# A change to a kernel

A Trainium2 kernel in raw Bass. Each change is traced through the code before it is run; then its result is given, and at the end why.

## The inputs

From the reference program:

~~~python
kernel_name = 'mk_conv_preact_d2_conv_nhwc256_r4_9e721c'
~~~

The reference program's inputs, by name, type and shape:

~~~text
x: float32 [8, 32, 32, 64]
L0_conv_wg: float32 [3, 3, 64]
L0_conv_wg1: float32 [3, 3, 64]
L0_conv_g_gamma: float32 [64]
L0_conv_g_beta: float32 [64]
L0_conv_g_mean: float32 [64]
L0_conv_g_var: float32 [64]
L0_conv_g1_gamma: float32 [64]
L0_conv_g1_beta: float32 [64]
L0_conv_g1_mean: float32 [64]
L0_conv_g1_var: float32 [64]
L0_conv_out_gamma: float32 [64]
L0_conv_out_beta: float32 [64]
L0_conv_out_mean: float32 [64]
L0_conv_out_var: float32 [64]
L1_conv_w_offset: float32 [3, 3, 64, 27]
L1_conv_b_offset: float32 [27]
L1_conv_filt: float32 [64, 64, 3, 3]
~~~

## The kernel

This version passes the check below. Parts that the changes do not touch are left out, as marked.

~~~python
import concourse.bass as bass
from concourse import mybir
from contextlib import ExitStack
import numpy as np
B, H, W, C = 8, 32, 32, 64
P = 128
IMGS = P // H
TILES = B // IMGS
WC = W * C
GROUP_SIZE = 2
GROUPS = C // GROUP_SIZE
K2 = 9
OFFS = 3 * K2
DT, BN_EPS, GN_EPS = 0.2, 0.001, 1e-05
STEPS = 5
# ... lines 16 to 20 left out
BANK = 512
NBANK = WC // BANK
# ... lines 23 to 40 stand in the diff
def build_program(nc, x_in, taps_in, offw_in, filt_in, bn_in, offb_in, const_in, out_dram):
    f32, i32, u32 = mybir.dt.float32, mybir.dt.int32, mybir.dt.uint32
# ... lines 43 to 45 left out
    with ExitStack() as ctx:
        def sb(name, shape, dt=f32):
            return ctx.enter_context(nc.sbuf_tensor(name, shape, dt))
        def psum(name, shape):
            return ctx.enter_context(nc.psum_tensor(name, shape, f32))
        def sem(name):
            return ctx.enter_context(nc.semaphore(name))
        const = sb("const", [P, C_ALL])
        eye = const[:, C_EYE:C_EYE + P]
# ... lines 55 to 66 stand in the diff
        bn_shift = sb("bn_shift", [P, 3, C])
        x1 = [sb(f"x1_{t}", [P, WC]) for t in range(TILES)]
        h_pad = [sb(f"h_pad{i}", [P, W + 2, C + 2]) for i in range(2)]
        scratch = sb("scratch", [P, (W + 2) * (C + 2)])
        xn_flat = scratch[:, 0:WC]
        gx_pad = scratch[:, :].rearrange("p (w c) -> p w c", c=C + 2)
# ... lines 73 to 75 left out
        xT = (shared[:, 0:WC], xT_mid[:, :], shared[:, WC:2 * WC])
        arr = [sb(f"arr{i}", [P, WC]) for i in range(7)]
        prod = shared[:, 0:SLOTS * BANK].rearrange("p (s n) -> p s n", n=BANK)
# ... lines 79 to 82 left out
        grstd = sb("grstd", [P, GROUPS])
        gtmp = sb("gtmp", [P, GROUPS])
        one = sb("one", [P, 1])
        pos_int = sb("pos_int", [P, W * 2 * K2], i32)
        corner_w = sb("corner_w", [P, TILES, W, K2 * 4])
# ... lines 88 to 97 stand in the diff
        s_const, s_taps, s_offw, s_filt, s_bn, s_offb = (
            sem(n) for n in ("const_in", "taps_in", "offw_in", "filt_in", "bn_in", "offb_in"))
# ... lines 100 to 114 left out
        s_bank = sem("bank_full")
        s_act = sem("bank_emptied_by_act")
# ... lines 117 to 122 stand in the diff
        s_prod = sem("product_ready")
        s_summed = sem("product_summed")
        s_hhalo = sem("h_halo_ready")
        s_xn2 = sem("xn2_ready")
        s_mask = sem("mask_ready")
# ... lines 128 to 137 stand in the diff
        s_v = sem("vector_step")
        s_a = sem("scalar_step")
        block = ctx.enter_context(nc.Block())
        def flat(a):
            return a.rearrange("p w c -> p (w c)")
        def wc(a):
# ... lines 144 to 162 stand in the diff
            for g in range(GATHER_GROUPS):
                stage(1, g)
                if g == GATHER_GROUPS - 1:
# ... lines 166 to 169 left out
        def _(sp):
            sp.dma_start(x1[0][:, :], x_in[0:P, :]).then_inc(s_x[0], 16)
            sp.dma_start(const[:, :], const_in).then_inc(s_const, 16)
            sp.dma_start(bn[:, :, :, :].rearrange("p a b c -> p (a b c)"),
# ... lines 174 to 182 stand in the diff
            for b in range(B):
                sp.dma_start(table[b * TY * TX:(b + 1) * TY * TX, :].rearrange("(y x) e -> y x e", y=TY),
                             corner_w[0:TY, :, :, :].rearrange("p t w k -> p (t w k)")[:, 0:ENTRY]
                             .unsqueeze(1).to_broadcast([TY, TX, ENTRY])).then_inc(s_cleared, 16)
            sp.wait_ge(s_cleared, 16 * B)
            for t in range(TILES):
                sp.wait_ge(s_xn2, t + 1)
                for i in range(IMGS):
                    rows = scratch[i * H:(i + 1) * H, 0:(W + 1) * C].rearrange("p (w c) -> p w c", c=C)
                    pairs = bass.AP(tensor=rows.tensor, offset=rows.offset,
                                    ap=[list(rows.ap[0]), [C, W + 1], [1, 2 * C]])
                    for half in range(2):
                        sp.dma_start(table_y[t * IMGS + i, LO - half:LO - half + H, 1:W + 2,
                                             half * 2 * C:(half + 1) * 2 * C], pairs).then_inc(s_table, 16)
            for t in range(TILES):
                with sp.Fori(0, GATHER_GROUPS, 1) as g:
                    sp.wait_ge(s_x2, g + (t * GATHER_GROUPS + 1))
                    sp.dma_start(out_dram[t * P:(t + 1) * P, bass.ds(g * (COLS * C), COLS * C)],
                                 x1[t][:, bass.ds(g * (COLS * C), COLS * C)]).then_inc(s_store, 16)
            sp.wait_ge(s_store, 16 * TILES * GATHER_GROUPS)
# ... lines 203 to 218 stand in the diff
                                    in_offset=bass.IndirectOffsetOnAxis(ap=index_now[:, half, j, k:k + 1], axis=0),
                                ).then_inc(s_pixels[j], 16)
        @block.vector
        def _(dve):
            steps = [0]
            def seq(ins):
                steps[0] += 1
                ins.then_inc(s_v, 1)
                dve.wait_ge(s_v, steps[0])
# ... lines 228 to 237 left out
            def group_norm(k, src, dst, square, ready):
                dve.tensor_reduce(rsum[:, :], src.rearrange("p w c -> p c w"), AX.X, ALU.add).then_inc(s_rsum, 1)
# ... lines 240 to 242 left out
                dve.tensor_tensor(grouped(dst), grouped(src), per_group(gmean), ALU.subtract).then_inc(s_centred, 1)
# ... lines 244 to 252 left out
                dve.tensor_tensor(grouped(dst), grouped(dst), per_group(grstd), ALU.mult).then_inc(ready, 1)
            def parameters():
                dve.wait_ge(s_bn, 16)
                gamma, beta, mean, var = (bn[:, i, :, :] for i in range(4))
                dve.tensor_scalar(var, var, BN_EPS, None, ALU.add).then_inc(s_bn_ve, 1)
# ... lines 258 to 267 left out
                seq(dve.tensor_tensor(cells, same_c.unsqueeze(1).to_broadcast([P, 24, C]),
                                      taps[:, :, :, :].rearrange("p a b g -> p (a b g)").unsqueeze(2)
                                      .to_broadcast([P, 24, C]), ALU.mult))
                rows = conv_w[:, :, :, :].rearrange("p a b c -> p (a b) c")
                dve.tensor_tensor(rows, rows, bn_scale[:, 0:2, :].rearrange("p g c -> p (g c)").unsqueeze(1)
# ... lines 273 to 285 stand in the diff
            def diffusion(t):
                A, Bq = arr[2][:, :], arr[3][:, :]
                den, r = arr[0][:, :], arr[1][:, :]
                dve.wait_ge(s_grad2, 2 * t + 2)
# ... lines 290 to 297 stand in the diff
                dve.wait_ge(s_pq, t + 1)
                seq(dve.tensor_scalar(arr[1][:, :], arr[0][:, :], -1.0, 1.0, ALU.mult, ALU.add))
                seq(dve.scalar_tensor_tensor(wc(arr[5][:, :]), wc(arr[1][:, :]), 2.0 * DT, wc(xn_flat),
# ... lines 301 to 308 stand in the diff
                            dst[:, 1 + q * cols:1 + (q + 1) * cols, 1:C + 1], both[:, :, g, :],
                            bn_shift[:, g, :].unsqueeze(1).to_broadcast([P, cols, C]), ALU.add)
                        if g == 1:
# ... lines 312 to 329 stand in the diff
            def chunk_products(t, it, q):
                n = (t * STEPS + it) * NBANK + q
                h, h0 = h_pad[it % 2], h_pad[0 if it == 0 else (it + 1) % 2]
                c = (it + q) % NBANK
                a, b = c * CHUNK_W, (c + 1) * CHUNK_W
                flat_cols = slice(c * BANK, (c + 1) * BANK)
# ... lines 336 to 342 stand in the diff
                    dve.wait_ge(s_hhalo, (t * (STEPS - 1) + it - 1) * NBANK + (3 if q == 0 else 4))
                for j, (coef, w0, c0) in enumerate(((6, 1, 1), (2, 1, 0), (1, 1, 2), (3, 0, 1), (0, 2, 1))):
                    m = n * PRODS + j
                    if m >= SLOTS:
# ... lines 347 to 353 stand in the diff
                                      wc(arr[coef][:, :])[:, a:b, :],
                                      h[:, a + w0:b + w0, c0:c0 + C], ALU.mult).then_inc(s_prod, 1)
            def chunk_end(t, it, q):
# ... lines 357 to 365 stand in the diff
                    chunk_products(t, it, q)
                    if q:
                        chunk_end(t, it, q - 1)
                    elif it:
# ... lines 370 to 415 stand in the diff
                seq(dve.tensor_tensor(corner[:, :, :, 3], wk(bottom), dx, ALU.mult))
                seq(dve.tensor_tensor(corner[:, :, :, 2], wk(bottom), corner[:, :, :, 3], ALU.subtract))
                seq(dve.tensor_tensor(corner[:, :, :, 1], wk(top), dx, ALU.mult))
                seq(dve.tensor_tensor(corner[:, :, :, 0], wk(top), corner[:, :, :, 1], ALU.subtract))
            def stage(t, k):
# ... lines 421 to 427 stand in the diff
                    group_norm(2 * t, wc(x1[t][:, :]), wc(xn_flat), arr[0][:, :], s_xn)
                    if t == 0:
                        parameters()
                    sobel(t)
                elif k == 1:
# ... lines 433 to 438 left out
                elif k < N_STAGES - 1:
                    iteration(t, k - 3)
                else:
                    add_conv(t)
# ... lines 443 to 449 stand in the diff
                    col = big * COLS + j
                    px = pixels[:, j, :, :]
                    quads = px.rearrange("p k (q c) -> p (k q) c", c=C)
                    dve.wait_ge(s_pixels[j], big * (16 * K2) + 16 * K2)
# ... lines 454 to 471 stand in the diff
            interleave(stage, group, groups_loop)
        @block.scalar
        def _(act):
            steps = [0]
            def seq(ins):
                steps[0] += 1
                ins.then_inc(s_a, 1)
                act.wait_ge(s_a, steps[0])
            def norm(k, centred, square):
                act.wait_ge(s_centred, k + 1)
                act.activation(wc(square), centred, ACT.Square).then_inc(s_square, 1)
                act.wait_ge(s_ve, k + 1)
                act.activation(grstd[:, :], gvar[:, :], ACT.Sqrt).then_inc(s_sd, 1)
            def channel_halo(h, a, b):
                act.activation(h[:, a + 1:b + 1, 0:1], h[:, a + 1:b + 1, C:C + 1], ACT.Copy)
                return act.activation(h[:, a + 1:b + 1, C + 1:C + 2], h[:, a + 1:b + 1, 1:2], ACT.Copy)
# ... lines 488 to 509 stand in the diff
                    column_halo(h, False)
                channel_halo(h, c * CHUNK_W, (c + 1) * CHUNK_W).then_inc(s_hhalo, 1)
            def stage(t, k):
                if k == 0:
                    norm(2 * t, wc(xn_flat), arr[0][:, :])
# ... lines 515 to 536 stand in the diff
                    seq(act.activation(inner(h_pad[1]), inner(h_pad[1]), ACT.Relu))
                    channel_halo(h_pad[1], 0, W).then_inc(s_gates, 1)
                elif k < N_STAGES - 1:
                    it = k - 3
                    if it:
                        chunk_halo(t, it - 1, NBANK - 1)
                    if it < STEPS - 1:
                        for q in range(NBANK - 1):
# ... lines 545 to 564 stand in the diff
            interleave(stage, group, groups_loop)
        @block.tensor
        def _(pe):
            def group_sums(k):
                pe.wait_ge(s_rsum, k + 1)
# ... lines 570 to 642 stand in the diff
                if first:
# ... lines 644 to 662 stand in the diff
                    group(t, g)
            interleave(stage, group, groups_loop)
def constants():
    row = np.arange(P)
    h = row % H
# ... lines 668 to 673 stand in the diff
        first = m - h[m]
        below = h[m] + 1 if h[m] < H - 1 else H - 2
        above = h[m] - 1 if h[m] > 0 else 1
        c[first + below, C_DIFF + m] += 1
# ... lines 678 to 687 left out
    for t in range(TILES):
        c[:, C_ENT + t] = (t * IMGS + image) * TY * TX + LO * TX + LO
    return c
def by_parity(w):
    none = np.zeros_like(w[:, 0])
# ... lines 693 to 699 stand in the diff
           L1_conv_filt):
    import concourse.bacc as bacc
    from concourse.bass_utils import run_bass_kernel_spmd
    bn = np.stack([L0_conv_g_gamma, L0_conv_g1_gamma, L0_conv_out_gamma,
                   L0_conv_g_beta, L0_conv_g1_beta, L0_conv_out_beta,
                   L0_conv_g_mean, L0_conv_g1_mean, L0_conv_out_mean,
# ... lines 706 to 714 stand in the diff
    }
# ... lines 716 to 722 left out
~~~

## The check

Each version is built for the chip and then run in the instruction-level simulator with its race detector on. The run must end, and the outputs must be finite and agree with the reference within bounds. A version can fail by a data race, a semaphore race, a deadlock, NaN or inf, wrong values, a read of memory that it has not written, or a refusal by the build. The simulator fills memory that was never written with NaN and refuses most reads of bytes that still belong to an earlier tile.

## Change 1, to the kernel above

~~~diff
--- before.py
+++ after.py
@@ -23,18 +23,25 @@
 CHUNK_W = BANK // C
 PAIRS = W // 2
 PAIRS_BANK = PAIRS // NBANK
-N_U, N_V, N_T, N_CONV, N_PDE = 0, 4, 8, 12, 20
-N_T2 = N_PDE + STEPS * NBANK
-N_OFF = N_T2 + 4
-N_ALL = N_OFF + 4
-ACT_ALL = 16
-DVE_ALL = N_ALL - ACT_ALL
+PLAN = ([("turn", q, "act") for q in range(NBANK)] + [("diff", q, "act") for q in range(NBANK)]
+        + [("smooth", q, "act") for q in range(NBANK)] + [("conv", q, "dve") for q in range(2 * NBANK)]
+        + [("own", q, "dve") for q in range(NBANK)] + [("pde", q, "dve") for q in range(STEPS * NBANK)]
+        + [("turn2", q, "act") for q in range(NBANK)]
+        + [("off", 0, "act"), ("off", 1, "act"), ("offback", 0, "dve"), ("off", 2, "act"), ("offback", 1, "dve"),
+           ("off", 3, "act"), ("offback", 2, "dve"), ("offback", 3, "dve")])
+N_ALL = len(PLAN)
+AT = {(what, q): n for n, (what, q, _) in enumerate(PLAN)}
+QUARTERS = NBANK
+QCOLS = W // QUARTERS
+OFFP = 32
 COLS = 4
 GATHER_GROUPS = W // COLS
-PAIRED = (K2 + 1) // 2
+PARTS = 3
+PART = K2 // PARTS
+PART_SLOTS = 3
 PRODS = 5
 SLOTS = 6
-C_EYE, C_ONES, C_DIFF, C_SMOOTH, C_MASK, C_BASE = 0, 128, 256, 384, 512, 576
+C_EYE, C_ONES, C_DIFF, C_SMOOTH, C_MASK, C_NEG, C_BASE = 0, 128, 256, 384, 512, 576, 704
 C_ENT = C_BASE + W * 2 * K2
 C_ALL = C_ENT + TILES
 N_STAGES = 9
@@ -55,12 +62,13 @@
         ones_block = const[:, C_ONES:C_ONES + P]
         diff_h = const[:, C_DIFF:C_DIFF + P]
         smooth_h = const[:, C_SMOOTH:C_SMOOTH + P]
+        minus_eye = const[:, C_NEG:C_NEG + P]
         same_c = const[:, C_MASK:C_MASK + C]
         base_pos = const[:, C_BASE:C_ENT].rearrange("p (w o) -> p w o", o=2 * K2)
         taps = sb("taps", [P, 3, 4, 2])
         conv_w = sb("conv_w", [P, 3, 4, 2 * C])
-        off_w = sb("off_w", [P, 3, 4, OFFS])
-        filt = sb("filt", [P, PAIRED, C])
+        off_w = sb("off_w", [P, 3, 3, 2 * OFFP])
+        filt = sb("filt", [P, K2, C])
         off_b = sb("off_b", [P, OFFS])
         bn = sb("bn", [P, 4, 3, C])
         bn_scale = sb("bn_scale", [P, 3, C])
@@ -88,10 +96,9 @@
         index = sb("index", [P, TILES * W * K2], u32)
         index_now = sb("index_now", [P, 2, COLS, K2], u32)
         pixels = sb("pixels", [P, COLS, K2, ENTRY])
-        sampled = sb("sampled", [P, 2, K2 * C])
-        sampled_T = sb("sampled_T", [P, 2, PAIRED, P])
+        sampled_T = sb("sampled_T", [P, 2, K2 * P])
         acc = psum("acc", [P, NBANK, BANK])
-        turned = psum("turned", [P, 12, P])
+        turned = psum("turned", [P, PART_SLOTS, BANK])
         misc = psum("misc", [P, BANK])
         out_ps = misc[:, 0:COLS * C]
         stat_ps = misc[:, COLS * C:COLS * C + C]
@@ -117,6 +124,8 @@
         s_dve = sem("bank_emptied_by_dve")
         s_grad = sem("gradients_ready")
         s_grad2 = sem("squared_gradients_ready")
+        s_den = sem("denominator_ready")
+        s_seed = sem("reciprocal_seed_ready")
         s_pq = sem("p_plus_q_ready")
         s_c0 = sem("c0_ready")
         s_gates = sem("gates_ready")
@@ -128,10 +137,10 @@
         s_index = sem("index_ready")
         s_copied = sem("indices_copied")
         s_pixels = [sem(f"pixels_in{j}") for j in range(COLS)]
-        s_sampled = sem("sampled_ready")
-        s_turned = sem("sampled_turned")
+        s_halved = sem("halved_ready")
+        s_part = sem("part_turned")
         s_sT = sem("sampled_T_ready")
-        s_weighted = sem("weighted_and_halved")
+        s_weighted = sem("weighted")
         s_out = sem("column_filtered")
         s_x2 = sem("group_added")
         s_store = sem("stored")
@@ -144,19 +153,19 @@
             return a.rearrange("p (w c) -> p w c", c=C)
         def inner(a):
             return a[:, 1:W + 1, 1:C + 1]
-        def wait_bank_empty(pe, t, n):
-            m = t * N_ALL + n - NBANK
-            if m < 0:
-                return
-            tt, k = divmod(m, N_ALL)
-            if k < N_CONV:
-                pe.wait_ge(s_act, tt * ACT_ALL + k + 1)
-            elif N_T2 <= k < N_OFF:
-                pe.wait_ge(s_act, tt * ACT_ALL + N_CONV + k - N_T2 + 1)
-            elif k < N_T2:
-                pe.wait_ge(s_dve, tt * DVE_ALL + k - N_CONV + 1)
-            else:
-                pe.wait_ge(s_dve, tt * DVE_ALL + N_T2 - N_CONV + k - N_OFF + 1)
+        def emptied(t, what, q):
+            n = AT[what, q]
+            who = PLAN[n][2]
+            mine = [p[2] for p in PLAN].count(who)
+            return {"act": s_act, "dve": s_dve}[who], t * mine + [p[2] for p in PLAN[:n + 1]].count(who)
+        def full(t, what, q):
+            return t * N_ALL + AT[what, q] + 1
+        def bank(what, q):
+            return acc[:, AT[what, q] % NBANK, :]
+        def wait_bank_empty(pe, t, what, q):
+            m = t * N_ALL + AT[what, q] - NBANK
+            if m >= 0:
+                pe.wait_ge(*emptied(m // N_ALL, *PLAN[m % N_ALL][:2]))
         def interleave(stage, group, groups_loop):
             for k in range(N_STAGES):
                 stage(0, k)
@@ -174,9 +183,9 @@
                          bn_in.to_broadcast([P, 12 * C])).then_inc(s_bn, 16)
             sp.dma_start(taps[:, :, :, :].rearrange("p a b c -> p (a b c)"), taps_in).then_inc(s_taps, 16)
             sp.dma_start(off_w[:, :, :, :].rearrange("p a b c -> p (a b c)"), offw_in).then_inc(s_offw, 16)
-            sp.dma_start(filt[:, 0:PAIRED - 1, :],
-                         filt_in[0:(PAIRED - 1) * P, :].rearrange("(j p) f -> p j f", p=P)).then_inc(s_filt, 16)
-            sp.dma_start(filt[C:P, PAIRED - 1, :], filt_in[(PAIRED - 1) * P:K2 * C, :]).then_inc(s_filt, 16)
+            for half in range(2):
+                sp.dma_start(filt[half * C:(half + 1) * C, :, :].rearrange("p k f -> p (k f)"), filt_in)\
+                  .then_inc(s_filt, 16)
             sp.dma_start(off_b[:, :], offb_in.to_broadcast([P, OFFS])).then_inc(s_offb, 16)
             sp.dma_start(x1[1][:, :], x_in[P:2 * P, :]).then_inc(s_x[1], 16)
             sp.wait_ge(s_zeros, 1)
@@ -203,16 +212,17 @@
         @block.gpsimd
         def _(pool):
             for t in range(TILES):
-                pool.wait_ge(s_index, t + 1)
                 pool.wait_ge(s_table, 16 * 2 * IMGS * (t + 1))
-                with pool.Fori(0, GATHER_GROUPS // 2, 1) as i:
+                with pool.Fori(0, QUARTERS, 1) as i:
+                    pool.wait_ge(s_index, i + (t * QUARTERS + 1))
                     for half in range(2):
                         first = i * 2 + (t * GATHER_GROUPS + half)
                         pool.tensor_copy(index_now[:, half, :, :].rearrange("p j k -> p (j k)"),
                                          index[:, bass.ds(first * (COLS * K2), COLS * K2)]).then_inc(s_copied, 1)
                         pool.wait_ge(s_copied, first + 1)
                         for j in range(COLS):
-                            pool.wait_ge(s_sampled, first * COLS + (j + 1))
+                            pool.wait_ge(s_part, first * (COLS * PARTS) + (j + 1) * PARTS)
+                            pool.nop()
                             for k in range(K2):
                                 pool.indirect_dma_start(
                                     out=pixels[:, j, k, :], out_offset=None, in_=table,
@@ -273,13 +283,13 @@
                                   .to_broadcast([P, 12, 2 * C]), ALU.mult).then_inc(s_conv_w, 1)
             def sobel(t):
                 u, v, gy, gx = (wc(arr[i][:, :]) for i in range(4))
-                dve.wait_ge(s_act, t * ACT_ALL + N_U + NBANK)
+                dve.wait_ge(*emptied(t, "diff", NBANK - 1))
                 seq(dve.tensor_tensor(gy[:, 1:W - 1, :], u[:, 0:W - 2, :], u[:, 2:W, :], ALU.add))
                 seq(dve.tensor_scalar(gy[:, 0, :], u[:, 1, :], 2.0, None, ALU.mult))
                 seq(dve.tensor_scalar(gy[:, W - 1, :], u[:, W - 2, :], 2.0, None, ALU.mult))
                 dve.scalar_tensor_tensor(arr[2][:, :], arr[0][:, :], 2.0, arr[2][:, :], ALU.mult, ALU.add)\
                    .then_inc(s_grad, 1)
-                dve.wait_ge(s_act, t * ACT_ALL + N_V + NBANK)
+                dve.wait_ge(*emptied(t, "smooth", NBANK - 1))
                 seq(dve.memset(gx[:, 0, :], 0.0))
                 seq(dve.memset(gx[:, W - 1, :], 0.0))
                 dve.tensor_tensor(gx[:, 1:W - 1, :], v[:, 2:W, :], v[:, 0:W - 2, :], ALU.subtract).then_inc(s_grad, 1)
@@ -290,8 +300,10 @@
                 seq(dve.scalar_tensor_tensor(den, A, 1.0, Bq, ALU.add, ALU.mult))
                 seq(dve.scalar_tensor_tensor(r, A, 3.5, Bq, ALU.mult, ALU.add))
                 seq(dve.scalar_tensor_tensor(den, den, 2.5, r, ALU.mult, ALU.add))
-                seq(dve.tensor_scalar(den, den, 4.5, None, ALU.add))
-                seq(dve.reciprocal(r, den))
+                dve.tensor_scalar(den, den, 4.5, None, ALU.add).then_inc(s_den, 1)
+                dve.wait_ge(s_seed, t + 1)
+                seq(dve.tensor_tensor(den, den, r, ALU.mult))
+                seq(dve.scalar_tensor_tensor(r, den, 2.0, r, ALU.subtract, ALU.mult, reverse0=True))
                 seq(dve.scalar_tensor_tensor(Bq, Bq, 1.0, r, ALU.add, ALU.mult))
                 seq(dve.scalar_tensor_tensor(A, A, 1.0, r, ALU.add, ALU.mult))
                 dve.tensor_tensor(arr[0][:, :], A, Bq, ALU.add).then_inc(s_pq, 1)
@@ -301,8 +313,8 @@
                                              ALU.mult, ALU.mult))
             def gate_banks(t, first):
                 for q in range(first, first + NBANK):
-                    dve.wait_ge(s_bank, t * N_ALL + N_CONV + q + 1)
-                    both = acc[:, q % NBANK, :].rearrange("p (w g c) -> p w g c", g=2, c=C)
+                    dve.wait_ge(s_bank, full(t, "conv", q))
+                    both = bank("conv", q).rearrange("p (w g c) -> p w g c", g=2, c=C)
                     for g, dst in enumerate((gx_pad, h_pad[1])):
                         cols = both.shape[1]
                         ins = dve.tensor_tensor(
@@ -312,18 +324,18 @@
                             ins.then_inc(s_dve, 1)
             def transport(t):
                 D, DAx = arr[1][:, :], arr[0][:, :]
-                own = wc(arr[6][:, :])
                 ay = h_pad[1]
                 dve.wait_ge(s_gates, 2 * t + 1)
-                seq(dve.tensor_tensor(own, gx_pad[:, 2:W + 2, 1:C + 1], gx_pad[:, 0:W, 1:C + 1], ALU.subtract))
                 dve.wait_ge(s_c0, t + 1)
                 seq(dve.tensor_tensor(wc(DAx), wc(D), inner(gx_pad), ALU.mult))
                 seq(dve.tensor_tensor(arr[3][:, :], arr[3][:, :], DAx, ALU.subtract))
                 seq(dve.scalar_tensor_tensor(DAx, DAx, 2.0, arr[3][:, :], ALU.mult, ALU.add))
                 dve.wait_ge(s_gates, 2 * t + 2)
-                seq(dve.tensor_tensor(own, own, ay[:, 1:W + 1, 2:C + 2], ALU.add))
-                seq(dve.tensor_tensor(own, own, ay[:, 1:W + 1, 0:C], ALU.subtract))
-                seq(dve.tensor_tensor(arr[6][:, :], arr[6][:, :], D, ALU.mult))
+                for q in range(NBANK):
+                    dve.wait_ge(s_bank, full(t, "own", q))
+                    cols = slice(q * BANK, (q + 1) * BANK)
+                    dve.tensor_tensor(arr[6][:, cols], bank("own", q), D[:, cols], ALU.mult).then_inc(s_dve, 1)
+                dve.wait_ge(*emptied(t, "own", NBANK - 1))
                 seq(dve.tensor_tensor(wc(D), wc(D), inner(ay), ALU.mult))
                 seq(dve.tensor_tensor(arr[2][:, :], arr[2][:, :], D, ALU.subtract))
                 seq(dve.scalar_tensor_tensor(D, D, 2.0, arr[2][:, :], ALU.mult, ALU.add))
@@ -336,7 +348,7 @@
                 kept = rest[:, n % 2, :].rearrange("p (w c) -> p w c", c=C)
                 k = it * NBANK + q
                 if k >= 2:
-                    dve.wait_ge(s_dve, t * DVE_ALL + N_PDE - N_CONV + k - 1)
+                    dve.wait_ge(*emptied(t, "pde", k - 2))
                 seq(dve.tensor_tensor(kept, wc(arr[4][:, :])[:, a:b, :], h0[:, a + 1:b + 1, 1:C + 1], ALU.mult))
                 seq(dve.tensor_tensor(rest[:, n % 2, :], rest[:, n % 2, :], arr[5][:, flat_cols], ALU.add))
                 if it:
@@ -347,7 +359,7 @@
                         pn, pj = divmod(m - SLOTS, PRODS)
                         if pj == PRODS - 1:
                             pt, pc = divmod(pn, STEPS * NBANK)
-                            dve.wait_ge(s_bank, pt * N_ALL + N_PDE + pc + 1)
+                            dve.wait_ge(s_bank, full(pt, "pde", pc))
                         else:
                             dve.wait_ge(s_summed, pn * (PRODS - 1) + pj + 1)
                     dve.tensor_tensor(prod[:, m % SLOTS, :].rearrange("p (w c) -> p w c", c=C),
@@ -357,9 +369,9 @@
                 n = (t * STEPS + it) * NBANK + q
                 c = (it + q) % NBANK
                 dst = h_pad[(it + 1) % 2]
-                dve.wait_ge(s_bank, t * N_ALL + N_PDE + it * NBANK + q + 1)
+                dve.wait_ge(s_bank, full(t, "pde", it * NBANK + q))
                 dve.tensor_tensor(dst[:, c * CHUNK_W + 1:(c + 1) * CHUNK_W + 1, 1:C + 1],
-                                  acc[:, q, :].rearrange("p (w c) -> p w c", c=C),
+                                  bank("pde", it * NBANK + q).rearrange("p (w c) -> p w c", c=C),
                                   rest[:, n % 2, :].rearrange("p (w c) -> p w c", c=C), ALU.add).then_inc(s_dve, 1)
             def iteration(t, it):
                 for q in range(NBANK):
@@ -370,46 +382,43 @@
                         chunk_end(t, it - 1, NBANK - 1)
             def add_conv(t):
                 chunk_end(t, STEPS - 1, NBANK - 1)
-                dve.wait_ge(s_dve, t * DVE_ALL + N_T2 - N_CONV)
+                dve.wait_ge(*emptied(t, "pde", STEPS * NBANK - 1))
                 y = wc(arr[0][:, :])
                 row = [P, W, C]
                 seq(dve.tensor_tensor(y, inner(h_pad[STEPS % 2]), bn_scale[:, 2, :].unsqueeze(1).to_broadcast(row), ALU.mult))
                 seq(dve.tensor_tensor(y, y, bn_shift[:, 2, :].unsqueeze(1).to_broadcast(row), ALU.add))
                 seq(dve.scalar_tensor_tensor(x1[t][:, :], arr[0][:, :], 0.0, x1[t][:, :], ALU.max, ALU.add))
-            def sampling(t):
-                z = arr[1][:, 0:W * OFFS].rearrange("p (w o) -> p w o", o=OFFS)
-                cols = W // NBANK
-                for q in range(NBANK):
-                    dve.wait_ge(s_bank, t * N_ALL + N_OFF + q + 1)
-                    if t == 0 and q == 0:
-                        dve.wait_ge(s_offb, 16)
-                    dve.tensor_tensor(z[:, q * cols:(q + 1) * cols, :],
-                                      acc[:, q, 0:cols * OFFS].rearrange("p (w o) -> p w o", o=OFFS),
-                                      off_b[:, :].unsqueeze(1).to_broadcast([P, cols, OFFS]), ALU.add)\
-                       .then_inc(s_dve, 1)
-                dve.wait_ge(s_dve, (t + 1) * DVE_ALL)
-                n, n9 = W * 2 * K2, W * K2
-                pos, low, above = arr[3][:, 0:n], arr[4][:, 0:n], arr[5][:, 0:n]
+            def sampling(t, q):
+                n, n9 = QCOLS * 2 * K2, QCOLS * K2
+                z = arr[1][:, q * QCOLS * OFFS:(q + 1) * QCOLS * OFFS].rearrange("p (w o) -> p w o", o=OFFS)
+                dve.wait_ge(s_bank, full(t, "offback", q))
+                if t == 0 and q == 0:
+                    dve.wait_ge(s_offb, 16)
+                dve.tensor_tensor(z, bank("offback", q)[:, 0:QCOLS * OFFP].rearrange("p (w o) -> p w o", o=OFFP)[:, :, 0:OFFS],
+                                  off_b[:, :].unsqueeze(1).to_broadcast([P, QCOLS, OFFS]), ALU.add).then_inc(s_dve, 1)
+                dve.wait_ge(*emptied(t, "offback", q))
                 def wo(a):
                     return a.rearrange("p (w o) -> p w o", o=2 * K2)
                 def wk(a):
                     return a.rearrange("p (w k) -> p w k", k=K2)
-                seq(dve.tensor_tensor(wo(pos), z[:, :, 0:2 * K2], base_pos, ALU.add))
+                pos, low, above = arr[3][:, 0:n], arr[4][:, 0:n], arr[5][:, 0:n]
+                seq(dve.tensor_tensor(wo(pos), z[:, :, 0:2 * K2], base_pos[:, q * QCOLS:(q + 1) * QCOLS, :], ALU.add))
                 seq(dve.tensor_scalar(pos, pos, CLIP_LOW, CLIP_HIGH, ALU.max, ALU.min))
-                seq(dve.tensor_copy(pos_int[:, :], pos))
-                seq(dve.tensor_copy(low, pos_int[:, :]))
+                seq(dve.tensor_copy(pos_int[:, 0:n], pos))
+                seq(dve.tensor_copy(low, pos_int[:, 0:n]))
                 seq(dve.tensor_tensor(above, low, pos, ALU.is_gt))
                 seq(dve.tensor_tensor(low, low, above, ALU.subtract))
-                entry = arr[6][:, 0:n9]
+                entry = above[:, 0:n9]
                 seq(dve.scalar_tensor_tensor(wk(entry), wo(low)[:, :, 0:K2], float(TX), wo(low)[:, :, K2:2 * K2],
                                              ALU.mult, ALU.add))
-                dve.tensor_scalar(index[:, t * n9:(t + 1) * n9], entry, const[:, C_ENT + t:C_ENT + t + 1], None,
+                at = t * W * K2 + q * n9
+                dve.tensor_scalar(index[:, at:at + n9], entry, const[:, C_ENT + t:C_ENT + t + 1], None,
                                   ALU.add).then_inc(s_index, 1)
                 seq(dve.tensor_tensor(pos, pos, low, ALU.subtract))
                 dy, dx = wo(pos)[:, :, 0:K2], wo(pos)[:, :, K2:2 * K2]
-                mask, bottom, top = arr[2][:, 0:n9], arr[0][:, 0:n9], arr[0][:, n9:2 * n9]
-                corner = corner_w[:, t, :, :].rearrange("p w (k j) -> p w k j", j=4)
-                dve.wait_ge(s_mask, t + 1)
+                mask, bottom, top = arr[2][:, q * n9:(q + 1) * n9], arr[0][:, 0:n9], arr[0][:, n9:2 * n9]
+                corner = corner_w[:, t, q * QCOLS:(q + 1) * QCOLS, :].rearrange("p w (k j) -> p w k j", j=4)
+                dve.wait_ge(s_mask, QUARTERS * t + q + 1)
                 dve.wait_ge(s_cleared, 16 * B)
                 seq(dve.tensor_tensor(wk(bottom), wk(mask), dy, ALU.mult))
                 seq(dve.tensor_tensor(top, mask, bottom, ALU.subtract))
@@ -421,7 +430,6 @@
                 if k == 0:
                     if t == 0:
                         dve.memset(corner_w[:, 0, :, :], 0.0).then_inc(s_zeros, 1)
-                        seq(dve.memset(filt[0:C, PAIRED - 1, :], 0.0))
                     dve.wait_ge(s_x[t], 16)
                     if t:
                         dve.wait_ge(s_table, 16 * 2 * IMGS * t)
@@ -443,7 +451,8 @@
                     seq(dve.memset(xn_pad[:, 0, :], 0.0))
                     seq(dve.memset(xn_pad[:, W + 1, :], 0.0))
                     group_norm(2 * t + 1, wc(x1[t][:, :]), xn_pad[:, 1:W + 1, :], arr[0][:, :], s_xn2)
-                    sampling(t)
+                    for q in range(QUARTERS):
+                        sampling(t, q)
             def group(t, g):
                 big = g + t * GATHER_GROUPS
                 for j in range(COLS):
@@ -454,18 +463,13 @@
                     weights = corner_w[:, t, :, :].rearrange("p w k -> p (w k)")[:, bass.ds(g * (COLS * 4 * K2) + j * 4 * K2, 4 * K2)]
                     dve.tensor_tensor(quads, quads, weights.unsqueeze(2).to_broadcast([P, 4 * K2, C]), ALU.mult)\
                        .then_inc(s_weighted, 1)
-                    dve.wait_ge(s_weighted, col * 2 + 1)
+                    dve.wait_ge(s_weighted, col + 1)
                     dve.tensor_tensor(px[:, :, 0:2 * C], px[:, :, 0:2 * C], px[:, :, 2 * C:4 * C], ALU.add)\
-                       .then_inc(s_weighted, 1)
-                    dve.wait_ge(s_weighted, col * 2 + 2)
-                    if not (isinstance(g, int) and big * COLS + j < 2):
-                        dve.wait_ge(s_turned, col - 1)
-                    dve.tensor_tensor(sampled[:, j % 2, :].rearrange("p (k c) -> p k c", c=C),
-                                      px[:, :, 0:C], px[:, :, C:2 * C], ALU.add).then_inc(s_sampled, 1)
+                       .then_inc(s_halved, 1)
                 dve.wait_ge(s_out, big * COLS + COLS)
                 here = x1[t][:, bass.ds(g * (COLS * C), COLS * C)]
                 dve.tensor_tensor(here, out_ps, here, ALU.add).then_inc(s_x2, 1)
-            dve.memset(one[:, :], 1.0).then_inc(s_sampled, COLS)
+            dve.memset(one[:, :], 1.0).then_inc(s_part, COLS * PARTS)
             def groups_loop(t):
                 with dve.Fori(0, GATHER_GROUPS, 1) as g:
                     group(t, g)
@@ -488,22 +492,27 @@
             def column_halo(h, right):
                 to, of = (W + 1, 1) if right else (0, W)
                 return act.activation(h[:, to, 1:C + 1], h[:, of, 1:C + 1], ACT.Copy)
-            def turn_banks(t, n):
+            def turn_banks(t, what):
                 def rows(a):
                     return a.rearrange("p (w h) -> p w h", h=H)
                 for q in range(NBANK):
-                    act.wait_ge(s_bank, t * N_ALL + n + q + 1)
-                    src = rows(acc[:, q, :])
+                    act.wait_ge(s_bank, full(t, what, q))
+                    src = rows(bank(what, q))
                     above, same, below = (rows(a[:, q * BANK:(q + 1) * BANK]) for a in xT)
                     act.activation(same, src, ACT.Copy)
                     act.activation(above[:, :, 1:H], src[:, :, 0:H - 1], ACT.Copy)
                     act.activation(above[:, :, 0], eye[:, 0:BANK // H], ACT.Copy, scale=0.0)
                     act.activation(below[:, :, H - 1], eye[:, 0:BANK // H], ACT.Copy, scale=0.0)
                     act.activation(below[:, :, 0:H - 1], src[:, :, 1:H], ACT.Copy).then_inc(s_act, 1)
+            def masks(t, q):
+                act.wait_ge(*emptied(t, "offback", q))
+                z = arr[1][:, q * QCOLS * OFFS:(q + 1) * QCOLS * OFFS].rearrange("p (w o) -> p w o", o=OFFS)
+                act.activation(arr[2][:, q * QCOLS * K2:(q + 1) * QCOLS * K2].rearrange("p (w k) -> p w k", k=K2),
+                               z[:, :, 2 * K2:OFFS], ACT.Sigmoid).then_inc(s_mask, 1)
             def chunk_halo(t, it, q):
                 c = (it + q) % NBANK
                 h = h_pad[(it + 1) % 2]
-                act.wait_ge(s_dve, t * DVE_ALL + N_PDE - N_CONV + it * NBANK + q + 1)
+                act.wait_ge(*emptied(t, "pde", it * NBANK + q))
                 if c == 0:
                     column_halo(h, True)
                 if c == NBANK - 1:
@@ -515,22 +524,25 @@
                     if t == 0:
                         act.wait_ge(s_bn_ve, 1)
                         act.activation(bn_scale[:, :, :], bn[:, 3, :, :], ACT.Sqrt).then_inc(s_bn_sd, 1)
-                    for i, n in enumerate((N_U, N_V)):
-                        act.wait_ge(s_bank, t * N_ALL + n + NBANK)
+                    turn_banks(t, "turn")
+                    for i, what in enumerate(("diff", "smooth")):
+                        act.wait_ge(s_bank, full(t, what, NBANK - 1))
                         act.activation(arr[i][:, :], flat(acc[:, :, :]), ACT.Copy).then_inc(s_act, NBANK)
                     for i in range(2):
                         act.wait_ge(s_grad, 2 * t + i + 1)
                         act.activation(arr[2 + i][:, :], arr[2 + i][:, :], ACT.Square, scale=0.5).then_inc(s_grad2, 1)
-                    turn_banks(t, N_T)
                     seq(act.activation(inner(h_pad[0]), wc(xn_flat), ACT.Copy))
                     column_halo(h_pad[0], True)
                     column_halo(h_pad[0], False)
                     channel_halo(h_pad[0], 0, W).then_inc(s_halo, 1)
                 elif k == 1:
+                    act.wait_ge(s_den, t + 1)
+                    seq(act.activation(arr[1][:, :], arr[0][:, :], ACT.Ln))
+                    act.activation(arr[1][:, :], arr[1][:, :], ACT.Exp, scale=-1.0).then_inc(s_seed, 1)
                     act.wait_ge(s_pq, t + 1)
                     act.activation(arr[4][:, :], arr[0][:, :], ACT.Identity, bias=one[:, 0:1], scale=-2.0).then_inc(s_c0, 1)
                 elif k == 2:
-                    act.wait_ge(s_dve, t * DVE_ALL + 2 * NBANK)
+                    act.wait_ge(*emptied(t, "conv", 2 * NBANK - 1))
                     seq(act.activation(inner(gx_pad), inner(gx_pad), ACT.Relu))
                     column_halo(gx_pad, True)
                     column_halo(gx_pad, False).then_inc(s_gates, 1)
@@ -545,20 +557,24 @@
                             chunk_halo(t, it, q)
                 else:
                     norm(2 * t + 1, xn_pad[:, 1:W + 1, :], arr[0][:, :])
-                    turn_banks(t, N_T2)
-                    act.wait_ge(s_dve, (t + 1) * DVE_ALL)
-                    act.activation(arr[2][:, 0:W * K2].rearrange("p (w k) -> p w k", k=K2),
-                                   arr[1][:, 0:W * OFFS].rearrange("p (w o) -> p w o", o=OFFS)[:, :, 2 * K2:OFFS],
-                                   ACT.Sigmoid).then_inc(s_mask, 1)
+                    turn_banks(t, "turn2")
+                    for q in range(QUARTERS):
+                        act.wait_ge(s_bank, full(t, "off", q))
+                        act.activation(arr[6][0:2 * OFFP, q * BANK:(q + 1) * BANK], bank("off", q)[0:2 * OFFP, :],
+                                       ACT.Copy).then_inc(s_act, 1)
+                        if q:
+                            masks(t, q - 1)
+                    masks(t, QUARTERS - 1)
             def group(t, g):
                 big = g + t * GATHER_GROUPS
                 for j in range(COLS):
                     col = big * COLS + j
-                    act.wait_ge(s_turned, col + 1)
                     if not (isinstance(g, int) and big * COLS + j < 2):
                         act.wait_ge(s_out, col - 1)
-                    act.activation(sampled_T[:, j % 2, :, :],
-                                   turned[:, (j % 2) * PAIRED:(j % 2 + 1) * PAIRED, :], ACT.Copy).then_inc(s_sT, 1)
+                    for r in range(PARTS):
+                        act.wait_ge(s_part, col * PARTS + (r + 1 + COLS * PARTS))
+                        act.activation(sampled_T[:, j % 2, r * PART * P:(r + 1) * PART * P],
+                                       turned[:, r, 0:PART * P], ACT.Copy).then_inc(s_sT, 1)
             def groups_loop(t):
                 with act.Fori(0, GATHER_GROUPS, 1) as g:
                     group(t, g)
@@ -570,73 +586,100 @@
                 if k == 0:
                     pe.wait_ge(s_const, 16)
                 pe.matmul(stat_ps, ones_block, rsum[:, :], start=True, stop=True).then_inc(s_stat, 1)
-            def turn(t, n, src):
+            def turn(t, what, src):
                 for q in range(NBANK):
-                    wait_bank_empty(pe, t, n + q)
+                    wait_bank_empty(pe, t, what, q)
                     for i in range(PAIRS_BANK):
                         pair = q * PAIRS_BANK + i
-                        ins = pe.transpose(acc[:, q, i * P:(i + 1) * P], src[:, pair * P:(pair + 1) * P], eye)
+                        ins = pe.transpose(bank(what, q)[:, i * P:(i + 1) * P], src[:, pair * P:(pair + 1) * P], eye)
                     ins.then_inc(s_bank, 1)
             def turned_pair(dh, pair):
                 return xT[dh][:, pair * P:(pair + 1) * P]
-            def conv(t, n, weights, width, per_bank):
-                for q in range(PAIRS // per_bank):
-                    wait_bank_empty(pe, t, n + q)
+            def depthwise(t):
+                per_bank = BANK // (4 * C)
+                for q in range(2 * NBANK):
+                    wait_bank_empty(pe, t, "conv", q)
                     for i in range(per_bank):
                         pair = q * per_bank + i
-                        at = i * 2 * width
-                        dst = acc[:, q % NBANK, at:at + 2 * width]
+                        dst = bank("conv", q)[:, i * 4 * C:(i + 1) * 4 * C]
                         for dh in range(3):
-                            w3 = weights[:, dh, :, :].rearrange("p a b -> p (a b)")
-                            last = dh == 2
-                            ins = pe.matmul(dst, turned_pair(dh, pair), w3[:, 0:2 * width],
-                                            start=dh == 0, stop=False)
+                            w3 = conv_w[:, dh, :, :].rearrange("p a b -> p (a b)")
+                            ins = pe.matmul(dst, turned_pair(dh, pair), w3[:, 0:4 * C], start=dh == 0, stop=False)
                             if pair > 0:
-                                ins = pe.matmul(dst[:, 0:width], turned_pair(dh, pair - 1),
-                                                w3[:, 2 * width:3 * width], start=False,
-                                                stop=last and pair == PAIRS - 1)
+                                ins = pe.matmul(dst[:, 0:2 * C], turned_pair(dh, pair - 1), w3[:, 4 * C:6 * C],
+                                                start=False, stop=dh == 2 and pair == PAIRS - 1)
                             if pair < PAIRS - 1:
-                                ins = pe.matmul(dst[:, width:2 * width], turned_pair(dh, pair + 1),
-                                                w3[:, 3 * width:4 * width], start=False, stop=last)
+                                ins = pe.matmul(dst[:, 2 * C:4 * C], turned_pair(dh, pair + 1), w3[:, 6 * C:8 * C],
+                                                start=False, stop=dh == 2)
                     ins.then_inc(s_bank, 1)
+            def offsets(t, q):
+                wait_bank_empty(pe, t, "off", q)
+                dst = bank("off", q)[0:2 * OFFP, :]
+                a, b = q * BANK, (q + 1) * BANK
+                for dh in range(3):
+                    pe.matmul(dst, off_w[:, dh, 0, :], xT[dh][:, a:b], start=dh == 0, stop=False)
+                    skip = P if q == 0 else 0
+                    pe.matmul(dst[:, skip:BANK], off_w[:, dh, 1, :], xT[dh][:, a - P + skip:b - P],
+                              start=False, stop=False)
+                    skip = P if q == QUARTERS - 1 else 0
+                    ins = pe.matmul(dst[:, 0:BANK - skip], off_w[:, dh, 2, :], xT[dh][:, a + P:b + P - skip],
+                                    start=False, stop=dh == 2)
+                ins.then_inc(s_bank, 1)
+            def offsets_back(t, q):
+                pe.wait_ge(*emptied(t, "off", q))
+                wait_bank_empty(pe, t, "offback", q)
+                for i in range(PAIRS_BANK):
+                    ins = pe.transpose(bank("offback", q)[:, i * 2 * OFFP:(i + 1) * 2 * OFFP],
+                                       arr[6][0:2 * OFFP, q * BANK + i * P:q * BANK + (i + 1) * P],
+                                       eye[0:2 * OFFP, 0:2 * OFFP])
+                ins.then_inc(s_bank, 1)
             def stage(t, k):
                 if k == 0:
                     group_sums(4 * t)
                     group_sums(4 * t + 1)
                     pe.wait_ge(s_xn, t + 1)
-                    for n, over_rows in ((N_U, diff_h), (N_V, smooth_h)):
+                    turn(t, "turn", xn_flat)
+                    for what, over_rows in (("diff", diff_h), ("smooth", smooth_h)):
                         for q in range(NBANK):
-                            wait_bank_empty(pe, t, n + q)
-                            pe.matmul(acc[:, q, :], over_rows,
-                                      xn_flat[:, q * BANK:(q + 1) * BANK],
+                            wait_bank_empty(pe, t, what, q)
+                            pe.matmul(bank(what, q), over_rows, xn_flat[:, q * BANK:(q + 1) * BANK],
                                       start=True, stop=True).then_inc(s_bank, 1)
-                    turn(t, N_T, xn_flat)
                 elif k == 1:
                     if t == 0:
                         pe.wait_ge(s_conv_w, 1)
-                    pe.wait_ge(s_act, t * ACT_ALL + N_CONV)
-                    conv(t, N_CONV, conv_w, 2 * C, 2)
+                    pe.wait_ge(*emptied(t, "turn", NBANK - 1))
+                    depthwise(t)
                 elif k == 2:
-                    pass
+                    pe.wait_ge(s_gates, 2 * t + 2)
+                    for q in range(NBANK):
+                        wait_bank_empty(pe, t, "own", q)
+                        a, b = q * CHUNK_W, (q + 1) * CHUNK_W
+                        pe.matmul(bank("own", q), eye, gx_pad[:, a + 2:b + 2, 1:C + 1], start=True, stop=False)
+                        pe.matmul(bank("own", q), minus_eye, gx_pad[:, a:b, 1:C + 1], start=False, stop=False)
+                        pe.matmul(bank("own", q), eye, h_pad[1][:, a + 1:b + 1, 2:C + 2], start=False, stop=False)
+                        pe.matmul(bank("own", q), minus_eye, h_pad[1][:, a + 1:b + 1, 0:C], start=False, stop=True)\
+                          .then_inc(s_bank, 1)
                 elif k < N_STAGES - 1:
                     it = k - 3
                     for q in range(NBANK):
                         n = (t * STEPS + it) * NBANK + q
-                        wait_bank_empty(pe, t, N_PDE + it * NBANK + q)
+                        wait_bank_empty(pe, t, "pde", it * NBANK + q)
                         for j in range(PRODS):
                             m = n * PRODS + j
                             pe.wait_ge(s_prod, m + 1)
-                            pe.matmul(acc[:, q, :], eye, prod[:, m % SLOTS, :], start=j == 0, stop=j == PRODS - 1)\
+                            pe.matmul(bank("pde", it * NBANK + q), eye, prod[:, m % SLOTS, :],
+                                      start=j == 0, stop=j == PRODS - 1)\
                               .then_inc(s_bank if j == PRODS - 1 else s_summed, 1)
                 else:
                     group_sums(4 * t + 2)
                     group_sums(4 * t + 3)
                     pe.wait_ge(s_xn2, t + 1)
-                    turn(t, N_T2, scratch[:, C:C + WC])
-                    pe.wait_ge(s_act, (t + 1) * ACT_ALL)
+                    turn(t, "turn2", scratch[:, C:C + WC])
+                    pe.wait_ge(*emptied(t, "turn2", NBANK - 1))
                     if t == 0:
                         pe.wait_ge(s_offw, 16)
-                    conv(t, N_OFF, off_w, OFFS, PAIRS_BANK)
+                    for what, q, _ in PLAN[AT["off", 0]:]:
+                        (offsets if what == "off" else offsets_back)(t, q)
             def group(t, g):
                 big = g + t * GATHER_GROUPS
                 first = isinstance(g, int) and t == 0 and g == 0
@@ -644,19 +687,21 @@
                     pe.wait_ge(s_filt, 32)
                 for j in range(COLS):
                     col = big * COLS + j
-                    pe.wait_ge(s_sampled, col + (1 + COLS))
-                    if not (first and j < 2):
-                        pe.wait_ge(s_sT, col - 1)
-                    for i in range(PAIRED):
-                        a = min(2 * i, K2 - 2) * C
-                        ins = pe.transpose(turned[:, (j % 2) * PAIRED + i, :], sampled[:, j % 2, a:a + P], eye)
-                    ins.then_inc(s_turned, 1)
-                    pe.wait_ge(s_sT, col + 1)
+                    pe.wait_ge(s_halved, col + 1)
+                    for r in range(PARTS):
+                        m = col * PARTS + r
+                        if not (first and j * PARTS + r < PART_SLOTS):
+                            pe.wait_ge(s_sT, m - (PART_SLOTS - 1))
+                        for i in range(PART):
+                            ins = pe.transpose(turned[:, r, i * P:(i + 1) * P],
+                                               pixels[:, j, r * PART + i, 0:2 * C], eye)
+                        ins.then_inc(s_part, 1)
+                    pe.wait_ge(s_sT, (col + 1) * PARTS)
                     if j == 0 and not first:
                         pe.wait_ge(s_x2, big)
-                    for i in range(PAIRED):
-                        ins = pe.matmul(out_ps[:, j * C:(j + 1) * C], sampled_T[:, j % 2, i, :], filt[:, i, :],
-                                        start=i == 0, stop=i == PAIRED - 1)
+                    for k in range(K2):
+                        ins = pe.matmul(out_ps[:, j * C:(j + 1) * C], sampled_T[:, j % 2, k * P:(k + 1) * P],
+                                        filt[:, k, :], start=k == 0, stop=k == K2 - 1)
                     ins.then_inc(s_out, 1)
             def groups_loop(t):
                 with pe.Fori(0, GATHER_GROUPS, 1) as g:
@@ -668,6 +713,7 @@
     image = row // H
     c = np.zeros((P, C_ALL), np.float32)
     c[:, C_EYE:C_EYE + P] = np.eye(P)
+    c[:, C_NEG:C_NEG + P] = -np.eye(P)
     same = image[:, None] == image[None, :]
     c[:, C_ONES:C_ONES + P] = same
     for m in range(P):
@@ -693,7 +739,12 @@
     even = np.stack([w[:, 1], w[:, 0], none, w[:, 2]], 0)
     odd = np.stack([w[:, 2], w[:, 1], w[:, 0], none], 0)
     both = np.stack([even, odd], 0)
-    return np.ascontiguousarray(both.transpose(0, 3, 2, 1, 4).reshape(P, -1))
+    return both.transpose(0, 3, 2, 1, 4).reshape(P, 3, 4, -1)
+def stationary(blocks):
+    blocks = np.pad(blocks, ((0, 0), (0, 0), (0, 0), (0, OFFP - OFFS)))
+    none = np.zeros_like(blocks[:, :, 0])
+    parts = [blocks[:, :, 0], blocks[:, :, 1], blocks[:, :, 2], none, none, blocks[:, :, 3]]
+    return np.ascontiguousarray(np.stack(parts, 2).reshape(P, -1))
 def kernel(x, L0_conv_wg, L0_conv_wg1, L0_conv_g_gamma, L0_conv_g_beta, L0_conv_g_mean, L0_conv_g_var,
            L0_conv_g1_gamma, L0_conv_g1_beta, L0_conv_g1_mean, L0_conv_g1_var, L0_conv_out_gamma,
            L0_conv_out_beta, L0_conv_out_mean, L0_conv_out_var, L1_conv_w_offset, L1_conv_b_offset,
@@ -706,9 +757,10 @@
                    L0_conv_g_var, L0_conv_g1_var, L0_conv_out_var], 0)
     arrays = {
         "x_in": np.ascontiguousarray(np.asarray(x).reshape(TILES * P, WC)),
-        "taps_in": by_parity(np.stack([np.asarray(L0_conv_wg), np.asarray(L0_conv_wg1)], -1)),
-        "offw_in": by_parity(np.asarray(L1_conv_w_offset)),
-        "filt_in": np.ascontiguousarray(np.asarray(L1_conv_filt).transpose(2, 3, 1, 0).reshape(K2 * C, C)),
+        "taps_in": np.ascontiguousarray(by_parity(np.stack([np.asarray(L0_conv_wg), np.asarray(L0_conv_wg1)], -1))
+                                        .reshape(P, -1)),
+        "offw_in": stationary(by_parity(np.asarray(L1_conv_w_offset))),
+        "filt_in": np.ascontiguousarray(np.asarray(L1_conv_filt).transpose(1, 2, 3, 0).reshape(C, K2 * C)),
         "bn_in": np.ascontiguousarray(bn.reshape(1, 12 * C)),
         "offb_in": np.ascontiguousarray(np.asarray(L1_conv_b_offset).reshape(1, OFFS)),
         "const_in": constants(),
~~~

### Trace

1. Hunks in order.
- Constants: `PLAN`/`AT` replace N_* offsets; OFFP=32, PARTS=PART=PART_SLOTS=3; const gains C_NEG, 128 columns.
- SBUF: off_w [P,3,3,64], filt [P,9,64], `sampled` gone, sampled_T [P,2,1152]. PSUM: `turned` [P,3,512].
- Semaphores: s_den, s_seed, s_halved, s_part added; s_sampled, s_turned gone.
- `emptied`, `full`, `bank`, `wait_bank_empty` derive from PLAN.
- SP loads filt into both partition halves. Pool waits per quarter, and on s_part.
- DVE: sobel waits, Newton reciprocal, own term from PSUM, sampling per quarter, one fewer add per column.
- ACT: turn before diff, Ln/Exp seed, off copies, masks per quarter, three-part sampled_T copy.
- PE: own by four matmuls, `offsets`/`offsets_back`, halves summed inside the filter matmul.
- Host: minus eye, `stationary`, new filt layout.

2. PLAN positions: turn 0-3, diff 4-7, smooth 8-11, conv 12-19, own 20-23, pde 24-43, turn2 44-47, off0 48, off1 49, offback0 50, off2 51, offback1 52, off3 53, offback2 54, offback3 55. N_ALL=56, divisible by 4. ACT empties 12+4+4=20 and DVE 8+4+20+4=36, and each engine's code runs in that order. `flat(acc[:, :, :])` needs diff q in bank q: 4%4=0, so it holds.

3. Does a bank get overwritten early? offback1 (52, bank 0) waits for off0 emptied; off3 (53, bank 1) waits for off1; offback2 (54) waits for DVE's offback0; offback3 (55) waits for off2. Tile 1's turn 0 has m=52, offback1. Own 0 waits for conv 4, pde 0 for own 0 (s_dve 9). Every predecessor in the bank is waited for.

4. Can the last stage deadlock? PE: off0, off1, back0 (needs ACT off0), off2, back1 (needs off1), off3, back2, back3. ACT: off0, off1, mask0 (needs DVE back0), off2, mask1, off3, mask2, mask3. DVE sampling(0) needs mask0, which ACT gives after DVE's z write. sampling(1) needs PE back1, needing only off1. off3 on ACT follows mask1, which needs back1, already issued before off3 on PE. No cycle.

5. offsets arithmetic. `stationary` packs (slot0,slot1), (slot2,none), (none,slot3), each 64 wide; 3*6*32=576 = 3*3*64. q=0 previous pair: dst[128:512] from xT[0:384]. q=3 next pair: dst[0:384] from xT[1664:2048]. Middle q=1: xT[384:896] and xT[640:1152]. The first matmul covers all 512 columns with start, so partial ones accumulate on written bits. Transposing arr[6][0:64, 128 columns] gives [128,64] per pair; four make 256 = 8*32, matching z's view with [0:27]. Values agree with the old parity convolution.

6. Is arr[6] safe for the off copy? DVE read it as coefficient 6 in pde; ACT reaches the copy after `norm(2t+1)`, whose s_centred follows those reads. The old `entry` in arr[6] moved to above[:, 0:72], after `low` has consumed it. Tile 1's arr[6] write follows DVE's own offback waits.

7. sampling: n=144, n9=72. index slice t*288+q*72; Pool's first=2i reads (2i)*36=72i, two groups of 36. `s_index, i + (t*4+1)` matches one increment per quarter. Mask waits 4t+q+1 match four increments per tile. The un-seq'd index write reads `entry`; the next quarter rewrites `above` only after later seq waits on the same strict FIFO engine.

8. s_part has two incrementing engines: DVE's memset gives 12, PE gives 3 per column. Could Pool's first waits (3, 6, 9, 12) be met by PE? PE's first increment needs s_halved 1, hence the first gather, hence Pool past 3, which only DVE's 12 can give. ACT's first wait is 13. For first=1, j=0 Pool waits 15: column 0 fully turned. Last, first=15, j=3: 15*12+12=192, column 59 done, whose pixels slot is reused by column 63. The DVE reader of 2C:4C is before PE through s_halved. One unambiguous chain.

9. turned slot r is a whole bank, 384 of 512 columns used. Column 1, r=0: m=3 waits s_sT>=1, ACT's copy of m=0; column 0 skips r=0..2. sampled_T's half is guarded by `s_out, col - 1`. PE filters after s_sT>=(col+1)*3. acc 4 + turned 3 + misc 1 = 8 banks.

10. Halves: px[0:128] holds two 64-channel partial sums; transposed, channel c sits on partitions c and 64+c. filt holds the same rows on both halves, so K=128 adds them. The host transpose (1,2,3,0) gives (c,kh,kw,f), flat [C,576]. Two DMAs give 32, the waited value. The removed zero memset has no remaining reader.

11. Reciprocal: DVE s_den, ACT Ln into arr[1] then Exp under seq, s_seed, DVE computes d*r then (2-d*r)*r. den is at least 4.5, since A and B are squares, so Ln is finite. The Trainium skill lists exp error at 165 ULP measured; Newton squares a small relative error away. arr[1]'s older value was consumed under seq before s_den. Whether `reverse0` is accepted, the Trainium skill does not say.

12. Own: PE waits s_gates 2t+2, so gx_pad columns 0 and 33 and h_pad[1] channel halos are written. Four matmuls give gx[w+1]-gx[w-1]+ay[c+1]-ay[c-1], 512 columns each; one PSUM bank is the skill's limit. DVE multiplies by D per bank, waits own 3, then overwrites D. Later h_pad[1] writes follow DVE's own waits. The moving operand is [P,8,64] against a flat 512 output; element counts agree.

13. Moved ACT turn: xT and prod share `shared`. Tile 1's turn waits for PE's turn bank, issued after all of tile 0's xT and prod reads, and matmuls finish in order. DVE's `rest` reads precede tile 1's s_xn. The h_pad[0] copy now falls before s_seed in ACT order, tightening xn_flat's reuse.

14. Space: sampled_T +4096, filt +1024, off_w +1008, const +512, sampled -4608: +2032 B. Summing printed buffers and hidden ones by their uses (shared 4096 words, xT_mid 2048, rest at worst separate 1024, small statistics) gives about 52,746 words, 210,984 B, below about 212,800; exact hidden allocations are left out.

15. No fault has been found. The riskiest new access is the in-place halved pixels read by PE and overwritten by Pool, closed by `pool.wait_ge(s_part, first * (COLS * PARTS) + (j + 1) * PARTS)`. What remains is builder acceptance of new operand forms and the unseen part of the space total. The version is expected to pass.

Verdict before the run: it passes the check (chance of passing: 83 in 100).

### Result

The version passed the check.

## Why change 1 passed

A near version failed with a data race:

~~~text
PsumBankConflict: PSUM bank conflict (core 0): Activation READ(turned) and the earlier PE WRITE(turned) both use PSUM bank 4, partitions 0-31, and nothing orders them: the earlier instruction is PE instruction #380 and engine Activation is only synchronized with PE instructions through #379.
Prior Instruction I-3408 :  PE Matmult out=[dt.float32@turned_set+384:[[1536, 128], [1, 128]]] in=[dt.float32@const_set:[[1282, 128], [1, 128]], dt.float32@pixels_set+768:[[9216, 128], [1, 128]]] start_tensor_calc=True stop_tensor_calc=True is_transpose=True tile_size=(128, 128) tile_position=(0, 0) 
[cut]
~~~

From that version to this one:

~~~diff
--- before.py
+++ after.py
@@ -39,5 +39,5 @@
 PARTS = 3
 PART = K2 // PARTS
-PART_SLOTS = 4
+PART_SLOTS = 3
 PRODS = 5
 SLOTS = 6
@@ -99,5 +99,5 @@
         sampled_T = sb("sampled_T", [P, 2, K2 * P])
         acc = psum("acc", [P, NBANK, BANK])
-        turned = psum("turned", [P, PART_SLOTS, PART * P])
+        turned = psum("turned", [P, PART_SLOTS, BANK])
         misc = psum("misc", [P, BANK])
         out_ps = misc[:, 0:COLS * C]
@@ -575,5 +575,5 @@
                         act.wait_ge(s_part, col * PARTS + (r + 1 + COLS * PARTS))
                         act.activation(sampled_T[:, j % 2, r * PART * P:(r + 1) * PART * P],
-                                       turned[:, (j * PARTS + r) % PART_SLOTS, :], ACT.Copy).then_inc(s_sT, 1)
+                                       turned[:, r, 0:PART * P], ACT.Copy).then_inc(s_sT, 1)
             def groups_loop(t):
                 with act.Fori(0, GATHER_GROUPS, 1) as g:
@@ -694,5 +694,5 @@
                             pe.wait_ge(s_sT, m - (PART_SLOTS - 1))
                         for i in range(PART):
-                            ins = pe.transpose(turned[:, (j * PARTS + r) % PART_SLOTS, i * P:(i + 1) * P],
+                            ins = pe.transpose(turned[:, r, i * P:(i + 1) * P],
                                                pixels[:, j, r * PART + i, 0:2 * C], eye)
                         ins.then_inc(s_part, 1)
~~~

The likeliest place to break was `turned`, where PE transposes run ahead of the ACT copies. The rule, from the Trainium skill's PSUM page, is that two engines may not touch one bank and quadrant at the same time, so PSUM is guarded by bank and not by address.

`turned = psum("turned", [P, PART_SLOTS, BANK])` gives each slot 512 fp32, one 2 KiB bank. ACT reading `turned[:, r, 0:PART * P]` and PE writing the next slot are therefore in different banks. Reuse of a slot is ordered by `pe.wait_ge(s_sT, m - (PART_SLOTS - 1))`: m=3 waits for 1, the copy of m=0. Banks are 4 (`acc`) + 3 + 1 (`misc`) = 8.

The near version had slots of `PART * P` = 384 fp32, 1536 B. Slot 0 filled bytes 0 to 1535 of bank 4, and slot 1 began at element 384 in that bank. The message's PE write, `turned_set+384` from `pixels_set+768`, is j=0, r=1, i=0. PE instruction #380 had no wait on the copy of slot 0, and ACT was synchronized only through #379. The ACT read is likely slot 0. Disjoint addresses did not help. Four slots of 1536 B also filled three banks, so whole-bank slots had to become three.

On a chip. No chip run of this version is shown, and a pass in the simulator leaves that open.

The trace in hindsight. The forecast was right. Step 9 decided it: slot r is a whole bank, m=3 waits for `s_sT` 1, and the banks sum to 8. Step 15 ranked the reuse of `pixels` as riskier, though the near version broke in `turned`.

Step 4 is false in "needing only off1": offback1 also calls `wait_bank_empty`, which waits for off0. That is `s_act` 20t+17, already implied by off1's 20t+18, so the deadlock conclusion stands.

The pass settles the doubts about `reverse0` and the space total. Step 14's total rested on buffers in left-out lines.

To carry over. When a PSUM buffer is cut into slots so that one engine fills the next while another drains the last, check in bytes that no bank holds parts of two slots, or that a wait orders every pair that shares a bank.
